# Two causal attention blocks with int8-weight feed-forward layers

A Trainium2 kernel in raw Bass, and a series of changes to it. Each change is traced through the code, then its result is given.

`project_a`, `attend_a` and `gather_a` compute a 16-head causal attention with a residual, `ffn` a quantised linear layer, and `pick_b` with `windows_b` a second attention over 128-token windows plus 32 picked keys. Each engine runs its own block, and semaphores with running counts order the engines. In `windows_b` PE fills PSUM banks 4 and 5 in turn with projections, turned probabilities and turned values, numbered by `t_index`, and ScalarE empties them: `t_ready` counts banks filled and `t_taken` banks emptied, 13 (`NTI`) per step with `ahead`. Both counters open at 7 (`TC`), and the first projection uses the offset `first` to match. Scores use banks 0 to 3, counted by `s_ready` and `s_taken`, and weighted values use banks 6 and 7.

## The inputs

The reference program's inputs, by name, type and shape:

~~~text
L0_attn_a_x: float32 [2, 1024, 128]
L0_attn_a_W: float32 [384, 128]
L0_attn_a_b: float32 [384]
L0_attn_b_norm_w: float32 [128]
L0_attn_b_w_q: float32 [128, 1024]
L0_attn_b_w_k: float32 [128, 1024]
L0_attn_b_w_v: float32 [128, 1024]
L0_attn_b_w_out: float32 [1024, 128]
L0_attn_b_scorer_w: float32 [128, 1]
L0_attn_b_scorer_b: float32 [1]
L0_ffn_weight_q: int8 [128, 128]
L0_ffn_weight_scale: float32 [128]
L0_ffn_bias: float32 [128]
~~~

## The kernel

This version passes the check below. Parts that the changes do not touch are left out, as marked.

~~~python
from contextlib import ExitStack
import concourse.bass as bass
from concourse import mybir
F32 = mybir.dt.float32
BF16 = mybir.dt.bfloat16
I32 = mybir.dt.int32
U32 = mybir.dt.uint32
ALU = mybir.AluOpType
ACT = mybir.ActivationFunctionType
X = mybir.AxisListType.X
P = 128
BATCH, SEQ, DIM = 2, 1024, 128
TILES = SEQ // P
NT = BATCH * TILES
BANK = 512
HEADS_A, HD_A = 16, 8
QUAD = 4
GROUPS = HEADS_A // QUAD
PARTS = 3
ROWS = PARTS * PARTS * HD_A
MROWS = ROWS + PARTS
BIG = -1.0e30
MAGIC = 1.5 * 2.0 ** 23
HEADS_B, HD_B = 16, 64
PAIRS = HEADS_B // 2
PICKED = 32
KEYS = P + PICKED
MAX_UNITS = []
# ... lines 29 to 31 left out
MAX_SLOTS = len(MAX_UNITS) + 1
PROB_GROUPS = []
# ... lines 34 to 38 left out
PROB_UNITS = []
for _g, (_c, _j, _lo, _w, _n) in enumerate(PROB_GROUPS):
    PROB_UNITS += [(_g, h, _n) for h in range(0, QUAD, _n)]
NG, NU = len(PROB_GROUPS), len(PROB_UNITS)
DIAG = [_j * P >= BANK * _c for _c, _j, *_ in PROB_GROUPS]
UNITS_OF = [[u for u, x in enumerate(PROB_UNITS) if x[0] == g] for g in range(NG)]
MASKED = [u for u, x in enumerate(PROB_UNITS) if DIAG[x[0]]]
PROB_SLOTS = NU // 2
SCORE_BANKS = 3
# ... lines 48 to 52 left out
def make_identity(pool, tile, made):
    pool.memset(tile[:], 0.0).then_inc(made, 1)
    pool.wait_ge(made, 1)
    pool.affine_select(out=tile[:], in_=tile[:], compare_op=ALU.not_equal, fill=1.0, base=0,
                       pattern=[[-1, P]], channel_multiplier=1).then_inc(made, 1)
def over(ap, shape):
    return ap.to_broadcast(shape)
class Chain:
# ... lines 61 to 66 left out
def build(nc, x, w, b, norm_w, w_q, w_k, w_v, w_out, scorer_w, scorer_b, ffn_w, ffn_s, ffn_b, out):
    xv = x.rearrange("b (t p) c -> p b t c", p=P)
    q_dram = nc.dram_tensor("q_dram", [PARTS, P, BATCH, SEQ], BF16, kind="Internal").ap()
    k_dram = nc.dram_tensor("k_dram", [PARTS, PARTS, P, BATCH, SEQ], BF16, kind="Internal").ap()
    v_dram = nc.dram_tensor("v_dram", [BATCH, GROUPS, P, TILES * QUAD * 32], F32, kind="Internal").ap()
    o_dram = nc.dram_tensor("o_dram", [BATCH, GROUPS, P, SEQ], F32, kind="Internal").ap()
    with ExitStack() as whole:
        def keep(name, shape, dt):
            return whole.enter_context(nc.sbuf_tensor(name, shape, dt))
        PS = whole.enter_context(nc.psum_tensor("PS", [P, 8, BANK], F32))
# ... lines 77 to 86 left out
def project_a(nc, PS, xs, ident, identb, causal, xv, w, b, q_dram, k_dram, v_dram):
    with ExitStack() as ctx:
        def sb(name, shape, dt):
            return ctx.enter_context(nc.sbuf_tensor(name, shape, dt))
        def sem(name):
            return ctx.enter_context(nc.semaphore(name))
# ... lines 93 to 119 left out
        def _(sp):
            for i in range(BATCH):
                sp.dma_start(xs[:, i], xv[:, i]).then_inc(x_in[i], 16)
            sp.dma_start(wsb[:], w.rearrange("(r p) c -> p r c", p=P)).then_inc(w_in, 16)
            for r in range(2):
                sp.dma_start(bcol[:, r:r + 1], b[P * r:P * (r + 1)].rearrange("(h d) -> d h", d=HD_A)[:, :, None],
                             allow_slow_non_contiguous=True).then_inc(w_in, 16)
            sp.dma_start(bvrow[:], over(b[2 * P:3 * P][None], [P, P])).then_inc(w_in, 16)
            for i in range(BATCH):
                sp.wait_ge(hi_made[0], 2 * (i + 1))
                sp.wait_ge(lo_made[0], i + 1)
                sp.dma_start(q_dram[:, :, i].rearrange("c p t -> p c t"), parts[:, 0, :, i]).then_inc(parts_out, 16)
                sp.wait_ge(hi_made[1], 2 * (i + 1))
                sp.wait_ge(lo_made[1], i + 1)
                for a in range(PARTS):
                    sp.dma_start(k_dram[a, :, :, i].rearrange("c p t -> p c t"),
                                 over(parts[:, 1, a, i][:, None], [P, PARTS, SEQ])).then_inc(parts_out, 16)
                sp.wait_ge(v_taken, TILES * (i + 1))
                sp.dma_start(v_dram[i].rearrange("g p n -> p g n"),
                             va[:, i].rearrange("p g j h d -> p g (j h d)")).then_inc(v_out, 16)
            sp.wait_ge(parts_out, 16 * 8)
            sp.wait_ge(v_out, 32)
        @block.gpsimd
        def _(pool):
            make_identity(pool, ident, id_made)
            make_identity(pool, identb, idb_made)
            pool.memset(causal[:], 0.0).then_inc(causal_made, 1)
            pool.wait_ge(causal_made, 1)
            pool.affine_select(out=causal[:], in_=causal[:], compare_op=ALU.is_ge, fill=BIG, base=0,
                               pattern=[[-1, P]], channel_multiplier=1).then_inc(causal_made, 1)
            pool.memset(va[:], 0.0).then_inc(va_made, 1)
            pool.wait_ge(va_made, 1)
            pool.memset(va[:, :, :, :, :, HD_A:HD_A + 1], 1.0).then_inc(va_made, 1)
            for i in range(BATCH):
                pool.wait_ge(hi_made[1], 2 * i + 1)
                pool.tensor_tensor(rest[:, 1, i], qk[:, 1, i], parts[:, 1, 0, i], ALU.subtract).then_inc(rest_made[1], 1)
                pool.wait_ge(rest_made[1], i + 1)
                pool.wait_ge(hi_made[1], 2 * i + 2)
                pool.tensor_tensor(parts[:, 1, 2, i], rest[:, 1, i], parts[:, 1, 1, i], ALU.subtract).then_inc(lo_made[1], 1)
# ... lines 159 to 185 left out
        def _(act):
# ... lines 187 to 194 left out
            for i in range(BATCH):
                for k in range(2):
                    act.wait_ge(hT_ready, 2 * i + k + 1)
                    act.activation(hT[:, i, BANK * k:BANK * (k + 1)], PS[:, 1 + 2 * i + k, :], ACT.Copy).then_inc(hT_copied, 1)
            for i in range(BATCH):
                for k in range(2):
# ... lines 201 to 203 left out
                for side, taken in ((1, k_taken), (0, q_taken)):
                    act.wait_ge(taken, 2 * (i + 1))
                    act.activation(parts[:, side, 0, i], qk[:, side, i], ACT.Copy).then_inc(hi_made[side], 1)
                for side in (1, 0):
                    act.wait_ge(rest_made[side], i + 1)
                    act.activation(parts[:, side, 1, i], rest[:, side, i], ACT.Copy).then_inc(hi_made[side], 1)
        @block.tensor
        def _(pe):
            pe.wait_ge(w_in, 64)
            pe.wait_ge(id_made, 2)
            for r in range(3):
# ... lines 215 to 223 left out
            for i in range(BATCH):
                for k in range(2):
# ... lines 226 to 235 left out
                    mm.then_inc(v_ready, 1)
def layer_norm(dve, chain, src, xc, sq, dst, st, i, centred, squared, varied, rooted, normed):
    chain(dve.tensor_reduce(st[0], src, X, ALU.add))
    chain(dve.tensor_scalar(st[1], st[0], 1.0 / DIM, None, ALU.mult))
    dve.tensor_tensor(xc, src, over(st[1][:, :, None], [P, TILES, DIM]), ALU.subtract).then_inc(centred, 1)
    dve.wait_ge(squared, i + 1)
    chain(dve.tensor_reduce(st[3], sq, X, ALU.add))
    dve.tensor_scalar(st[2], st[3], 1.0 / DIM, 1e-5, ALU.mult, ALU.add).then_inc(varied, 1)
    dve.wait_ge(rooted, i + 1)
    chain(dve.reciprocal(st[0], st[2]))
    dve.tensor_tensor(dst, xc, over(st[0][:, :, None], [P, TILES, DIM]), ALU.mult).then_inc(normed, 1)
def layer_norm_act(act, xc, sq, var, i, centred, squared, varied, rooted):
    act.wait_ge(centred, i + 1)
# ... lines 249 to 251 left out
def attend_a(nc, PS, ident, identb, causal, q_dram, k_dram, v_dram, o_dram):
    with ExitStack() as ctx:
        def sb(name, shape, dt):
            return ctx.enter_context(nc.sbuf_tensor(name, shape, dt))
        def sem(name):
            return ctx.enter_context(nc.semaphore(name))
# ... lines 258 to 279 left out
        CREDIT = SCORE_BANKS
        MCREDIT = 2
        LOADS = (PARTS + 1) * 16
# ... lines 283 to 293 left out
        def _(sp):
            load_stacks(sp, 0, 0, q1, k1, max_loaded[0])
            sp.wait_ge(ones_made, 1)
            load_stacks(sp, 0, 0, q2, k2, prob_loaded[0])
            load_v(sp, 0, 0)
            load_stacks(sp, 0, 1, q1, k1, max_loaded[1])
            def step(i, par, more_max, more_prob):
                q = i * 2 + par
                sp.wait_ge(parts_ready, q + 1)
                for h in range(QUAD):
                    n = PARTS * TILES
                    sp.dma_start(q2[ROWS:MROWS, par, h], nT[n * h:n * (h + 1), par]).then_inc(rows_loaded[par], 16)
                if more_max:
                    sp.wait_ge(max_scored, q * MAX_SLOTS + MAX_SLOTS)
                    sp.sem_inc(sp_met, 1)
                    load_stacks(sp, i + 1, par, q1, k1, max_loaded[par])
                if more_prob:
                    sp.wait_ge(summed, q * NG)
                    sp.sem_inc(sp_met, 1)
                    load_stacks(sp, i + par, 1 - par, q2, k2, prob_loaded[1 - par])
                    load_v(sp, i + par, 1 - par)
                for c in range(2):
                    sp.wait_ge(o_copied, q * 2 + c + 1)
                    sp.sem_inc(sp_met, 1)
                    sp.dma_start(o_dram[par, bass.ds(i, 1), :, BANK * c:BANK * (c + 1)].rearrange("g p n -> p (g n)"),
                                 ob[:, c]).then_inc(o_out[c], 16)
# ... lines 320 to 327 left out
        def _(pool):
            pool.memset(k2[64:96], 1.0).then_inc(ones_made, 1)
            zero = pool.to_reg(0.0)
            def step(i, par):
                for n, u in enumerate(MASKED):
                    g, h0, nh = PROB_UNITS[u]
                    w = PROB_GROUPS[g][3]
                    s = (NU * par + u) % PROB_SLOTS
                    pool.wait_ge(exped, i * (2 * NU) + NU * par + u + 1 + CREDIT)
                    pool.sem_inc(pool_met, 1)
                    v = probs[:, s, 0:nh * w].rearrange("p (h w) -> p h w", h=nh)[:, :, 0:P]
                    pool.affine_select(out=v, in_=v, compare_op=ALU.is_ge, fill=zero, base=0,
                                       pattern=[[0, nh], [1, P]], channel_multiplier=-1).then_inc(masked, 1)
            with pool.Fori(0, GROUPS - 1) as i:
                step(i, 0)
                step(i, 1)
            step(GROUPS - 1, 0)
            step(GROUPS - 1, 1)
        @block.vector
        def _(dve):
            dve.sem_inc(max_drained, MCREDIT)
            def maxima(i, par):
                q = i * 2 + par
                for k, (t, h0, nh) in enumerate(MAX_UNITS):
# ... lines 352 to 359 left out
                    dve.wait_ge(max_scored, q * MAX_SLOTS + k + 1)
                    dve.tensor_reduce(neg[:, par, h0:h0 + nh, t], src, X, ALU.max, negate=True).then_inc(max_drained, 1)
                dve.wait_ge(max_drained, q * MAX_SLOTS + MAX_SLOTS - 1 + MCREDIT)
                np_ = nparts[:, par]
# ... lines 364 to 366 left out
                dve.wait_ge(neg_chain, q * 4 + 2)
                dve.tensor_copy(np_[:, :, 1], nrest[:, par]).then_inc(neg_chain, 1)
                dve.wait_ge(neg_chain, q * 4 + 3)
                dve.tensor_tensor(np_[:, :, 2], nrest[:, par], np_[:, :, 1], ALU.subtract).then_inc(neg_chain, 1)
                s = (MAX_SLOTS * par + MAX_SLOTS - 1) % 2
                dve.wait_ge(max_scored, q * MAX_SLOTS + MAX_SLOTS)
                dve.wait_ge(rows_loaded[par], i * 64)
                dve.tensor_copy(nT[:, par], PS[0:96, 2 * s, 0:P // 2].bitcast(BF16)).then_inc(parts_ready, 1)
                dve.wait_ge(parts_ready, q + 1)
                dve.sem_inc(max_drained, 1)
            maxima(0, 0)
            with dve.Fori(0, GROUPS - 1) as i:
                maxima(i, 1)
# ... lines 380 to 382 left out
        def _(act):
            act.sem_inc(exped, CREDIT)
            def step(i, par):
                q = i * 2 + par
                for u, (g, h0, nh) in enumerate(PROB_UNITS):
                    w = PROB_GROUPS[g][3]
                    at = NU * par + u
                    if at >= PROB_SLOTS:
                        act.wait_ge(summed, i * (2 * NG) + NG * ((at - PROB_SLOTS) // NU) + PROB_UNITS[(at - PROB_SLOTS) % NU][0] + 1)
                    else:
                        act.wait_ge(summed, i * (2 * NG))
                    act.wait_ge(scored, i * (2 * NU) + at + 1)
                    act.activation(probs[:, at % PROB_SLOTS, 0:nh * w], PS[:, 4 + at % SCORE_BANKS, 0:nh * w],
                                   ACT.Exp).then_inc(exped, 1)
                    if u == UNITS_OF[4][3]:
                        copy_out(i, par, 0)
                copy_out(i, par, 1)
            def copy_out(i, par, c):
                q = i * 2 + par
                act.wait_ge(o_out[c], q * 16)
                act.wait_ge(summed, q * NG + (4 if c == 0 else NG))
                act.activation(ob[:, c], PS[:, 7, :], ACT.Copy).then_inc(o_copied, 1)
            with act.Fori(0, GROUPS - 1) as i:
                step(i, 0)
# ... lines 407 to 410 left out
        def _(pe):
# ... lines 412 to 438 left out
            def score(i, par, u):
# ... lines 440 to 442 left out
                if u == 0:
                    pe.wait_ge(prob_loaded[par], (i + 1) * (LOADS + 16))
                    pe.wait_ge(rows_loaded[par], (i + 1) * 64)
                pe.wait_ge(exped, i * (2 * NU) + last_in_bank(at) + 1 + CREDIT)
                for n in range(nh):
# ... lines 448 to 450 left out
            def weigh(i, par, g):
# ... lines 452 to 460 left out
                for h in range(QUAD):
                    u = UNITS_OF[g][h // per]
                    s = (NU * par + u) % PROB_SLOTS
                    mm = pe.matmul(PS[32 * h:32 * (h + 1), 7, lo - BANK * c:BANK], vb[:, par, j, h],
                                   probs[:, s, (h % per) * w:(h % per + 1) * w], start=j == 0, stop=j == 4 * c + 3)
                mm.then_inc(summed, 1)
            def step(i, par, ahead):
                i1, par1 = (i, 1) if par == 0 else (i + 1, 0)
                todo = list(range(MAX_SLOTS)) if ahead else []
                share = len(todo) / (NG + 1)
                taken = 0
                for g in range(NG + 1):
                    while todo and taken < share * (g + 1):
                        maximum(i1, par1, todo.pop(0))
                        taken += 1
                    if g < NG:
                        for u in UNITS_OF[g]:
                            score(i, par, u)
                    if g:
                        weigh(i, par, g - 1)
# ... lines 481 to 487 left out
def gather_a(nc, PS, xs, ident, o_dram):
    with ExitStack() as ctx:
        def sb(name, shape, dt):
            return ctx.enter_context(nc.sbuf_tensor(name, shape, dt))
        def sem(name):
            return ctx.enter_context(nc.semaphore(name))
# ... lines 494 to 500 left out
        def _(sp):
            for i in range(BATCH):
                sp.dma_start(oT[:, i], o_dram[i].rearrange("g p n -> p g n")).then_inc(o_in[i], 16)
        @block.tensor
        def _(pe):
            for i in range(BATCH):
                pe.wait_ge(o_in[i], 16)
                for t in range(TILES):
                    n = i * TILES + t
                    if n >= 8:
                        pe.wait_ge(scaled, n - 7)
                    for g in range(GROUPS):
                        mm = pe.transpose(PS[:, n % 8, P * g:P * (g + 1)], oT[:, i, g, P * t:P * (t + 1)], ident[:])
                    mm.then_inc(turned, 1)
        @block.vector
        def _(dve):
            for n in range(NT):
                bank = PS[:, n % 8, :].rearrange("p (h d) -> p h d", d=32)
                dve.wait_ge(turned, n + 1)
                dve.reciprocal(inv[:, n], bank[:, :, HD_A]).then_inc(inverted, 1)
                dve.wait_ge(inverted, n + 1)
                dve.tensor_tensor(y[:, n // TILES, n % TILES].rearrange("p (h d) -> p h d", d=HD_A), bank[:, :, 0:HD_A],
                                  over(inv[:, n, :, None], [P, HEADS_A, HD_A]), ALU.mult).then_inc(scaled, 1)
        @block.gpsimd
        def _(pool):
            for n in range(NT):
                pool.wait_ge(scaled, n + 1)
                i, t = n // TILES, n % TILES
                pool.tensor_tensor(xs[:, i, t], xs[:, i, t], y[:, i, t], ALU.add).then_inc(added, 1)
def ffn(nc, PS, xs, identb, wq, ws, wb, out):
    with ExitStack() as ctx:
        def sb(name, shape, dt):
            return ctx.enter_context(nc.sbuf_tensor(name + ("_2" if out is not None else "_1"), shape, dt))
        def sem(name):
            return ctx.enter_context(nc.semaphore(name + ("_2" if out is not None else "_1")))
        shape = [P, BATCH, TILES, DIM]
        w64 = sb("w64", [P, P, 2], I32)
        wbf = sb("wbf", [P, P], BF16)
        wqT = sb("wqT", [P, P], BF16)
        wsrow = sb("wsrow", [P, P], F32)
        brow = sb("brow", [P, P], F32)
        xc, sq, xn = sb("fxc", shape, F32), sb("fsq", shape, F32), sb("fxn", shape, F32)
        st = sb("fst", [P, 4, BATCH, TILES], F32)
# ... lines 544 to 551 left out
        divided, clipped, rounded = sem("divided"), sem("clipped"), sem("rounded")
        turned, copied, multiplied, rescaled = sem("fturned"), sem("fcopied"), sem("multiplied"), sem("rescaled")
        biased, weighted, added, stored = sem("biased"), sem("weighted"), sem("fadded"), sem("fstored")
        block = ctx.enter_context(nc.Block())
        @block.sync
        def _(sp):
            sp.dma_start(w64[:].rearrange("p c w -> p (c w)"), wq.bitcast(I32)).then_inc(w_in, 16)
            sp.dma_start(wsrow[:], over(ws[None], [P, P])).then_inc(w_in, 16)
            sp.dma_start(brow[:], over(wb[None], [P, P])).then_inc(w_in, 16)
            if out is not None:
                for i in range(BATCH):
                    sp.wait_ge(added, i + 1)
                    sp.dma_start(out[:, i], xs[:, i]).then_inc(stored, 16)
                sp.wait_ge(stored, 16 * BATCH)
        @block.vector
        def _(dve):
            chain = Chain(dve, dve_chain)
            for i in range(BATCH):
                layer_norm(dve, chain, xs[:, i], xc[:, i], sq[:, i], xn[:, i], [st[:, k, i] for k in range(4)],
                           i, centred, squared, varied, rooted, normed)
                dve.wait_ge(normed, i + 1)
                chain(dve.tensor_reduce(amax[:, 0, i], xn[:, i], X, ALU.max, apply_absolute_value=True))
                chain(dve.tensor_scalar(amax[:, 2, i], amax[:, 0, i], 1e-6, 1.0 / 127.0, ALU.max, ALU.mult))
                chain(dve.reciprocal(amax[:, 3, i], amax[:, 2, i]))
                dve.tensor_tensor(xc[:, i], xn[:, i], over(amax[:, 3, i, :, None], [P, TILES, DIM]), ALU.mult).then_inc(divided, 1)
                dve.wait_ge(clipped, i + 1)
                dve.tensor_scalar(xq[:, i], xc[:, i], MAGIC, MAGIC, ALU.add, ALU.subtract).then_inc(rounded, 1)
            for i in range(BATCH):
                dve.wait_ge(w_in, 48)
                dve.wait_ge(rescaled, TILES * (i + 1))
                dve.tensor_tensor(xn[:, i], acc[:, i], over(wsrow[:, None], [P, TILES, P]), ALU.mult).then_inc(weighted, 1)
                dve.wait_ge(weighted, i + 1)
                dve.wait_ge(biased, i + 1)
                dve.tensor_tensor(xs[:, i], xs[:, i], xn[:, i], ALU.add).then_inc(added, 1)
        @block.gpsimd
        def _(pool):
            for i in range(BATCH):
                pool.wait_ge(divided, i + 1)
                pool.tensor_scalar(xc[:, i], xc[:, i], 127.0, -128.0, ALU.min, ALU.max).then_inc(clipped, 1)
            for i in range(BATCH):
                pool.wait_ge(w_in, 48)
                pool.tensor_tensor(xs[:, i], xs[:, i], over(brow[:, None], [P, TILES, P]), ALU.add).then_inc(biased, 1)
        @block.scalar
        def _(act):
            act.wait_ge(w_in, 48)
            act.activation(wbf[:], w64[:, :, 0], ACT.Copy).then_inc(w_cast, 1)
            for i in range(BATCH):
                layer_norm_act(act, xc[:, i], sq[:, i], st[:, 2, i], i, centred, squared, varied, rooted)
                if i == 0:
                    act.wait_ge(w_turned, 1)
                    act.activation(wqT[:], PS[:, 6, 0:P // 2].bitcast(BF16), ACT.Copy).then_inc(w_copied, 1)
            for i in range(BATCH):
                act.wait_ge(turned, i + 1)
                act.activation(xqT[:, i], PS[:, i].bitcast(BF16), ACT.Copy).then_inc(copied, 1)
                for t in range(TILES):
                    if t % 4 == 0:
                        act.wait_ge(multiplied, 2 * i + t // 4 + 1)
                    act.activation(acc[:, i, t], PS[:, 2 + 2 * i + t // 4, P * (t % 4):P * (t % 4 + 1)], ACT.Copy,
                                   scale=amax[:, 2, i, t:t + 1]).then_inc(rescaled, 1)
        @block.tensor
        def _(pe):
            pe.wait_ge(w_cast, 1)
            pe.transpose(PS[:, 6, 0:P // 2].bitcast(BF16), wbf[:], identb[:]).then_inc(w_turned, 1)
            for i in range(BATCH):
                pe.wait_ge(rounded, i + 1)
                for t in range(TILES):
                    mm = pe.transpose(PS[:, i, P // 2 * t:P // 2 * (t + 1)].bitcast(BF16), xq[:, i, t], identb[:])
                mm.then_inc(turned, 1)
            pe.wait_ge(w_copied, 1)
            for i in range(BATCH):
                pe.wait_ge(copied, i + 1)
                for t in range(TILES):
                    mm = pe.matmul(PS[:, 2 + 2 * i + t // 4, P * (t % 4):P * (t % 4 + 1)], xqT[:, i, P * t:P * (t + 1)], wqT[:],
                                   start=True, stop=True)
                    if t % 4 == 3:
                        mm.then_inc(multiplied, 1)
def attend_b(nc, PS, xs, ident, identb, causal, norm_w, w_q, w_k, w_v, w_out, scorer_w, scorer_b):
    with ExitStack() as ctx:
        def sb(name, shape, dt):
            return ctx.enter_context(nc.sbuf_tensor(name, shape, dt))
# ... lines 632 to 641 left out
def pick_b(nc, PS, xs, ident, causal, norm_w, w_q, w_k, w_v, w_out, scorer_w, scorer_b, wq, wk, wv, wo, hT, masks, kT, vg):
    with ExitStack() as ctx:
        def sb(name, shape, dt):
            return ctx.enter_context(nc.sbuf_tensor(name, shape, dt))
        def sem(name):
            return ctx.enter_context(nc.semaphore(name))
# ... lines 648 to 677 left out
        def _(sp):
            sp.dma_start(nw[:], norm_w[:, None], allow_slow_non_contiguous=True).then_inc(s_in, 16)
            sp.dma_start(scb[:], over(scorer_b[None], [BATCH, 1]), allow_slow_non_contiguous=True).then_inc(s_in, 16)
            sp.wait_ge(scw_zeroed, 1)
            for i in range(BATCH):
                sp.dma_start(scw[:, i, i:i + 1], scorer_w, allow_slow_non_contiguous=True).then_inc(s_in, 16)
            for dst, src in ((wk, w_k), (wv, w_v), (wq, w_q)):
                sp.dma_start(dst[:], src).then_inc(w_in, 16)
            sp.dma_start(wo[:], w_out.rearrange("(r p) n -> p r n", p=P)).then_inc(w_in, 16)
            sp.wait_ge(w_in, 64)
        @block.gpsimd
        def _(pool):
            pool.memset(scw[:], 0.0).then_inc(scw_zeroed, 1)
            pool.memset(vg[:], 0.0).then_inc(vg_zeroed, 1)
            pool.iota(token[:], [[P, TILES]], base=0, channel_multiplier=1, allow_small_or_imprecise_dtypes=True).then_inc(consts, 1)
            pool.memset(rows[:], 0.0).then_inc(consts, 1)
            pool.wait_ge(consts, 2)
            pool.affine_select(out=rows[:], in_=rows[:], compare_op=ALU.not_equal, fill=1.0, base=0,
                               pattern=[[-1, BATCH], [0, P]], channel_multiplier=1).then_inc(consts, 1)
            for i in range(BATCH):
                pool.tensor_copy(masks[:, i, :, 0:P], over(causal[:, None], [P, TILES, P])).then_inc(causal_copied, 1)
            for i in range(BATCH):
                pool.wait_ge(normed, i + 1)
                pool.tensor_tensor(xs[:, i], xs[:, i], xn[:, i], ALU.add).then_inc(summed, 1)
        @block.vector
        def _(dve):
            chain = Chain(dve, dve_chain)
            for i in range(BATCH):
# ... lines 706 to 711 left out
                chain(dve.reciprocal(st2[:, 0, i], st2[:, 2, i]))
                dve.tensor_tensor(hn[:, i], xn[:, i], over(st2[:, 0, i, :, None], [P, TILES, DIM]), ALU.mult).then_inc(rmsed, 1)
            dve.wait_ge(s_in, 64)
            dve.wait_ge(scored, 1)
# ... lines 716 to 728 left out
            for i in range(BATCH):
                at = over(picked[:, i][:, None], [P, TILES, PICKED])
                own = over(token[:, :, None], [P, TILES, PICKED])
                dve.tensor_tensor(onehot[:, i], at, own, ALU.is_equal).then_inc(onehots, 1)
                chain(dve.tensor_tensor(later[:, i], at, own, ALU.is_gt))
                dve.tensor_scalar(masks[:, i, :, P:KEYS], later[:, i], BIG, None, ALU.mult).then_inc(masked, 1)
            dve.wait_ge(kg_ready, 1)
            for i in range(BATCH):
                dve.tensor_copy(kT[:, i, :, P:KEYS], PS[:, 0].rearrange("p (r b g) -> p r b g", r=PAIRS, b=BATCH)[:, :, i]).then_inc(kg_copied, 1)
            dve.wait_ge(vg_zeroed, 1)
            for r in range(4):
                dve.memset(vg[32 * r:32 * (r + 1), :, :, r, HD_B:HD_B + 1], 1.0).then_inc(vg_copied, 1)
            for i in range(BATCH):
                dve.wait_ge(vg_ready, i + 1)
                for r in range(4):
                    src = PS[32 * r:32 * (r + 1), 2 + 2 * i:4 + 2 * i, :].rearrange("p b n -> p (b n)").rearrange(
                        "p (g r d) -> p g r d", g=HEADS_B // 4, r=4)[:, :, r]
                    dve.tensor_copy(vg[32 * r:32 * (r + 1), i, :, r, 0:HD_B], src).then_inc(vg_copied, 1)
        @block.scalar
        def _(act):
            for i in range(BATCH):
                layer_norm_act(act, xc[:, i], sq[:, i], st[:, 2, i], i, centred, squared, varied, rooted)
                act.wait_ge(normed, i + 1)
                act.activation(sq[:, i], xn[:, i], ACT.Square).then_inc(squared2, 1)
                act.wait_ge(varied2, i + 1)
                act.activation(st2[:, 2, i], st2[:, 2, i], ACT.Sqrt).then_inc(rooted2, 1)
            act.wait_ge(s_in, 64)
            for i in range(BATCH):
                for k in range(2):
                    act.wait_ge(turned, 2 * i + k + 1)
                    act.activation(hT[:, i, BANK * k:BANK * (k + 1)], PS[:, 2 * i + k, :], ACT.Copy, scale=nw[:, 0:1]).then_inc(copied, 1)
            for i in range(BATCH):
                act.wait_ge(gathered, i + 1)
                act.activation(hg[:, i], over(PS[:, 7, PICKED * i:PICKED * (i + 1)][:, None], [P, 4, PICKED]), ACT.Copy,
                               scale=nw[:, 0:1]).then_inc(hg_copied, 1)
        @block.tensor
        def _(pe):
# ... lines 766 to 788 left out
            pe.wait_ge(hg_copied, BATCH)
            pe.wait_ge(w_in, 64)
            for r in range(PAIRS):
                mm = pe.matmul(PS[:, 0, BATCH * PICKED * r:BATCH * PICKED * (r + 1)], wk[:, P * r:P * (r + 1)], hg[:, :, 0], start=True, stop=True)
# ... lines 793 to 800 left out
def windows_b(nc, PS, xs, ident, identb, wq, wk, wv, wo, hT, masks, kT, vg):
    with ExitStack() as ctx:
        def sb(name, shape, dt):
            return ctx.enter_context(nc.sbuf_tensor(name, shape, dt))
        def sem(name):
            return ctx.enter_context(nc.semaphore(name))
# ... lines 807 to 826 left out
        UNITS = [(0, 6), (6, 6), (12, 4)]
        T = {"q0": 0, "q1": 1, "k0": 2, "k1": 3, "v0": 4, "v1": 5, "pg": 6, "p0": 7, "p1": 8, "p2": 9, "p3": 10, "o0": 11, "o1": 12}
        NTI = len(T)
        NO = 5
        OC = 1
        TC = NTI - 6
        def t_index(i, par, name, first=False):
            n = (i * 2 + par) * NTI + T[name] + (TC if first else 0)
            if T[name] < 6:
                return n
            return n + (NTI - 6 if isinstance(i, int) and (i, par) == (TILES - 1, 1) else NTI)
        def t_bank(par, name, first=False):
            return 4 + t_index(0, par, name, first) % 2
        @block.sync
        def _(sp):
            def load(i, par):
                sp.dma_start(hw[:, par], hT[:, par, bass.ds(i * P, P)]).then_inc(h_in[par], 16)
                sp.dma_start(mw[:, par], masks[:, par, bass.ds(i, 1)].rearrange("p o k -> p (o k)")).then_inc(m_in[par], 16)
            load(0, 0)
            load(0, 1)
            def step(i):
                for par in range(2):
                    sp.wait_ge(t_ready, (i * 2 + par + 1) * NTI)
                    sp.sem_inc(sp_met, 1)
                    sp.wait_ge(s_ready, (i * 2 + par) * 3 + 3)
                    sp.sem_inc(sp_met, 1)
                    load(i + 1, par)
            with sp.Fori(0, TILES - 1) as i:
                step(i)
        @block.gpsimd
        def _(pool):
            pool.memset(vw[:, :, :, HD_B:HD_B + 1], 1.0).then_inc(v_ones, 1)
        @block.vector
        def _(dve):
            dve.sem_inc(o_taken, OC)
            def softmax(i, par, u):
                n = (i * 2 + par) * 3 + u
                h0, nh = UNITS[u]
                s = 2 * ((3 * par + u) % 2)
                per = nh // 2
                full = PS[:, s:s + 2, 0:KEYS * per].rearrange("p b (h k) -> p b h k", h=per)
                mx = nmax[:, par, h0:h0 + nh].rearrange("p (h b) -> p b h", b=2)
                dve.wait_ge(s_ready, n + 1)
                dve.tensor_reduce(mx, full, X, ALU.max).then_inc(s_maxed, 1)
                if u == 0:
                    dve.wait_ge(t_ready, (i * 2 + par) * NTI)
                dve.wait_ge(s_maxed, n + 1)
                for b in range(2):
                    ins = dve.tensor_tensor(pr[:, par, h0 + b:h0 + nh:2], full[:, b], over(mx[:, b][:, :, None], [P, per, KEYS]),
                                            ALU.subtract)
                ins.then_inc(s_taken, 1)
            def values(i, par, g):
                n = i * 2 + par
                bank = PS[:, 6 + (NO * par + g) % 2, 0:4 * (HD_B + 1)].rearrange("p (h d) -> p h d", h=4)
                dve.wait_ge(o_ready, n * NO + g + 1)
                dve.reciprocal(inv[:, par, 4 * g:4 * g + 4], bank[:, :, HD_B]).then_inc(o_inv, 1)
                if g == 0:
                    dve.wait_ge(t_ready, n * NTI + NTI)
                dve.wait_ge(o_inv, n * 4 + g + 1)
                dve.tensor_tensor(o[:, 4 * g:4 * g + 4], bank[:, :, 0:HD_B], over(inv[:, par, 4 * g:4 * g + 4, None], [P, 4, HD_B]),
# ... lines 887 to 892 left out
            def step(i, par, ahead):
                i1, par1 = (i, 1) if par == 0 else (i + 1, 0)
                for g in range(4):
                    values(i, par, g)
                if ahead:
                    softmax(i1, par1, 0)
                    softmax(i1, par1, 1)
                output(i, par)
                if ahead:
                    softmax(i1, par1, 2)
# ... lines 903 to 905 left out
                step(i, 0, True)
                step(i, 1, True)
            step(TILES - 1, 0, True)
            step(TILES - 1, 1, False)
        @block.scalar
        def _(act):
            act.sem_inc(t_taken, TC)
            def take(i, par, name, first=False):
                n = i * 2 + par
                bank = PS[:, t_bank(par, name, first), :]
                four = bank.rearrange("p (r t) -> p r t", r=4)
                act.wait_ge(t_ready, t_index(i, par, name, first) + 1)
                k = int(name[-1]) if name != "pg" else 0
                if name[0] == "q":
                    if k == 0:
                        act.wait_ge(s_ready, n * 3)
                    ins = act.activation(qT[:, par, 4 * k:4 * k + 4], four, ACT.Copy, scale=float(HD_B) ** -0.5)
                elif name[0] == "k":
# ... lines 924 to 931 left out
                else:
                    ins = act.activation(oT[:, 4 * k:4 * k + 4], four, ACT.Copy)
                ins.then_inc(t_taken, 1)
            def exponential(i, par, u):
                n = (i * 2 + par) * 3 + u
                h0, nh = UNITS[u]
                act.wait_ge(s_taken, n + 1)
                v = pr[:, par, h0:h0 + nh, 0:P]
                act.activation(v, v, ACT.Exp).then_inc(exped, 1)
                if u == 2:
                    act.activation(prg[:, par], pr[:, par, :, P:KEYS], ACT.Exp).then_inc(exped, 1)
            def step(i, par, ahead):
                i1, par1 = (i, 1) if par == 0 else (i + 1, 0)
                if ahead:
                    for name in ("q0", "q1", "k0", "k1", "v0", "v1"):
                        take(i1, par1, name)
                for name in ("pg", "p0", "p1", "p2", "p3"):
                    take(i, par, name)
                if ahead:
                    exponential(i1, par1, 0)
                    exponential(i1, par1, 1)
                take(i, par, "o0")
                take(i, par, "o1")
                if ahead:
                    exponential(i1, par1, 2)
            for name in ("q0", "q1", "k0", "k1", "v0", "v1"):
                take(0, 0, name, first=True)
            for u in range(3):
                exponential(0, 0, u)
            with act.Fori(0, TILES - 1) as i:
                step(i, 0, True)
                step(i, 1, True)
            step(TILES - 1, 0, True)
            step(TILES - 1, 1, False)
        @block.tensor
        def _(pe):
            pe.sem_inc(t_ready, TC)
            def item(i, par, name, first=False):
                pe.wait_ge(t_taken, t_index(i, par, name, first) - 1)
                return PS[:, t_bank(par, name, first), :]
            def project(i, par, first=False):
                pe.wait_ge(h_in[par], (i + 1) * 16)
                for name, w in (("q", wq), ("k", wk)):
                    for k in range(2):
                        bank = item(i, par, f"{name}{k}", first)
                        for r in range(4):
                            c = P * (4 * k + r)
                            mm = pe.matmul(bank[:, P * r:P * (r + 1)], w[:, c:c + P], hw[:, par], start=True, stop=True)
                        mm.then_inc(t_ready, 1)
                for k in range(2):
                    bank = item(i, par, f"v{k}", first)
                    pe.matmul(bank, hw[:, par], wv[:, BANK * k:BANK * (k + 1)], start=True, stop=True).then_inc(t_ready, 1)
            def scores(i, par, u, first=False, free=False):
                n = (i * 2 + par) * 3 + u
                h0, nh = UNITS[u]
                s = 2 * ((3 * par + u) % 2)
                if u == 0:
                    pe.wait_ge(t_taken, t_index(i, par, "k1", first) + 1)
                    pe.wait_ge(m_in[par], (i + 1) * 16)
                if not free:
                    pe.wait_ge(s_taken, n - 1)
                per = nh // 2
                for k in range(per):
                    for b in range(2):
                        lo = HD_B * b
                        pe.matmul(PS[:, s + b, KEYS * k:KEYS * (k + 1)], qT[lo:lo + HD_B, par, h0 // 2 + k],
                                  kT[lo:lo + HD_B, par, h0 // 2 + k], start=k == 0, stop=False, skip_group_check=True)
                for b in range(2):
                    mm = pe.matmul(PS[:, s + b, 0:KEYS * per], identb[:], over(mw[:, par][:, None], [P, per, KEYS]),
                                   start=False, stop=True, skip_group_check=True)
                mm.then_inc(s_ready, 1)
            def turn_probs(i, par, name):
                bank = item(i, par, name)
                if name == "pg":
                    pe.wait_ge(exped, (i * 2 + par) * 4 + 4)
                for r in range(4):
# ... lines 1008 to 1011 left out
                    mm = pe.transpose(bank[:, P * r:P * (r + 1)], src, ident[:])
                mm.then_inc(t_ready, 1)
            def weigh(i, par, g):
                n = i * 2 + par
                bank = PS[:, 6 + (NO * par + g) % 2, 0:4 * (HD_B + 1)]
                pe.wait_ge(o_taken, n * NO + g - 1 + OC)
                pe.wait_ge(t_taken, t_index(i, par, f"p{g}") + 1)
                pe.matmul(bank, pgT[:, g], vg[:, par, g].rearrange("p h d -> p (h d)"), start=True, stop=False, skip_group_check=True)
                for r in range(4):
# ... lines 1021 to 1024 left out
            def turn_values(i, par, k):
# ... lines 1026 to 1028 left out
                for r in range(4):
                    e = 2 * (4 * k + r)
                    mm = pe.transpose(bank[:, P * r:P * (r + 1)], o[:, e:e + 2].rearrange("p h d -> p (h d)"), ident[:])
                mm.then_inc(t_ready, 1)
            def output(i, par):
                n = i * 2 + par
                pe.wait_ge(t_taken, t_index(i, par, "o1") + 1)
                bank = PS[:, 6 + (NO * par + 4) % 2, 0:DIM]
                pe.wait_ge(o_taken, n * NO + 4 - 1 + OC)
# ... lines 1038 to 1040 left out
            def step(i, par, ahead):
                i1, par1 = (i, 1) if par == 0 else (i + 1, 0)
                if ahead:
                    project(i1, par1)
                turn_probs(i, par, "pg")
                turn_probs(i, par, "p0")
                turn_probs(i, par, "p1")
                weigh(i, par, 0)
                turn_probs(i, par, "p2")
                weigh(i, par, 1)
                turn_probs(i, par, "p3")
                weigh(i, par, 2)
                weigh(i, par, 3)
                if ahead:
                    scores(i1, par1, 0)
                    scores(i1, par1, 1)
                turn_values(i, par, 0)
                turn_values(i, par, 1)
                output(i, par)
                if ahead:
                    scores(i1, par1, 2)
            pe.wait_ge(v_ones, 1)
            project(0, 0, first=True)
            for u in range(3):
                scores(0, 0, u, first=True, free=u < 2)
            with pe.Fori(0, TILES - 1) as i:
                step(i, 0, True)
                step(i, 1, True)
            step(TILES - 1, 0, True)
            step(TILES - 1, 1, False)
_INS = ["L0_attn_a_x", "L0_attn_a_W", "L0_attn_a_b", "L0_attn_b_norm_w", "L0_attn_b_w_q", "L0_attn_b_w_k", "L0_attn_b_w_v",
        "L0_attn_b_w_out", "L0_attn_b_scorer_w", "L0_attn_b_scorer_b", "L0_ffn_weight_q", "L0_ffn_weight_scale",
        "L0_ffn_bias"]
def kernel(**inputs):
    import numpy as _np
    import concourse.bacc as _bacc
    from concourse import mybir as _mybir
    from concourse.bass_utils import run_bass_kernel_spmd as _run
    nc = _bacc.Bacc("TRN2", target_bir_lowering=False, num_devices=1)
    arrays, args = {}, []
    for name in _INS:
        a = _np.ascontiguousarray(inputs[name])
        if a.dtype.kind in "iu":
            a = a.astype(_np.int64)
        arrays[f"in_{name}_dram"] = a
        args.append(nc.dram_tensor(f"in_{name}_dram", a.shape, _mybir.dt.from_np(a.dtype), kind="ExternalInput").ap())
    args.append(nc.dram_tensor("out_dram", (BATCH, SEQ, DIM), F32, kind="ExternalOutput").ap())
    build(nc, *args)
    return _run(nc, [arrays], core_ids=[0]).results[0]["out_dram"]
~~~

## The check

Each version is built for the chip and then run in the instruction-level simulator with its race detector on. The run must end, and the outputs must be finite and agree with the reference within bounds. A version can fail by a data race (a PSUM bank conflict among them), a semaphore race, a deadlock, NaN or inf, wrong values, a read of memory that it has not written, or a refusal by the build. The simulator fills memory that was never written with NaN and refuses most reads of bytes that still belong to an earlier tile.

## Change 1, to the kernel above

~~~diff
--- before.py
+++ after.py
@@ -3,7 +3,7 @@
 from concourse import mybir
 F32 = mybir.dt.float32
 BF16 = mybir.dt.bfloat16
-I32 = mybir.dt.int32
+I8 = mybir.dt.int8
 U32 = mybir.dt.uint32
 ALU = mybir.AluOpType
 ACT = mybir.ActivationFunctionType
@@ -370,7 +370,10 @@
                 dve.tensor_tensor(np_[:, :, 2], nrest[:, par], np_[:, :, 1], ALU.subtract).then_inc(neg_chain, 1)
                 s = (MAX_SLOTS * par + MAX_SLOTS - 1) % 2
                 dve.wait_ge(max_scored, q * MAX_SLOTS + MAX_SLOTS)
-                dve.wait_ge(rows_loaded[par], i * 64)
+                if par == 0:
+                    dve.wait_ge(rows_loaded[0], i * 64)
+                else:
+                    dve.wait_ge(rows_loaded[1], i * 64)
                 dve.tensor_copy(nT[:, par], PS[0:96, 2 * s, 0:P // 2].bitcast(BF16)).then_inc(parts_ready, 1)
                 dve.wait_ge(parts_ready, q + 1)
                 dve.sem_inc(max_drained, 1)
@@ -534,7 +537,7 @@
         def sem(name):
             return ctx.enter_context(nc.semaphore(name + ("_2" if out is not None else "_1")))
         shape = [P, BATCH, TILES, DIM]
-        w64 = sb("w64", [P, P, 2], I32)
+        w8 = sb("w8", [P, P], I8)
         wbf = sb("wbf", [P, P], BF16)
         wqT = sb("wqT", [P, P], BF16)
         wsrow = sb("wsrow", [P, P], F32)
@@ -555,7 +558,7 @@
         block = ctx.enter_context(nc.Block())
         @block.sync
         def _(sp):
-            sp.dma_start(w64[:].rearrange("p c w -> p (c w)"), wq.bitcast(I32)).then_inc(w_in, 16)
+            sp.dma_start(w8[:], wq).then_inc(w_in, 16)
             sp.dma_start(wsrow[:], over(ws[None], [P, P])).then_inc(w_in, 16)
             sp.dma_start(brow[:], over(wb[None], [P, P])).then_inc(w_in, 16)
             if out is not None:
@@ -594,7 +597,7 @@
         @block.scalar
         def _(act):
             act.wait_ge(w_in, 48)
-            act.activation(wbf[:], w64[:, :, 0], ACT.Copy).then_inc(w_cast, 1)
+            act.activation(wbf[:], w8[:], ACT.Copy).then_inc(w_cast, 1)
             for i in range(BATCH):
                 layer_norm_act(act, xc[:, i], sq[:, i], st[:, 2, i], i, centred, squared, varied, rooted)
                 if i == 0:
@@ -847,7 +850,6 @@
             def step(i):
                 for par in range(2):
                     sp.wait_ge(t_ready, (i * 2 + par + 1) * NTI)
-                    sp.sem_inc(sp_met, 1)
                     sp.wait_ge(s_ready, (i * 2 + par) * 3 + 3)
                     sp.sem_inc(sp_met, 1)
                     load(i + 1, par)
@@ -1080,8 +1082,6 @@
     arrays, args = {}, []
     for name in _INS:
         a = _np.ascontiguousarray(inputs[name])
-        if a.dtype.kind in "iu":
-            a = a.astype(_np.int64)
         arrays[f"in_{name}_dram"] = a
         args.append(nc.dram_tensor(f"in_{name}_dram", a.shape, _mybir.dt.from_np(a.dtype), kind="ExternalInput").ap())
     args.append(nc.dram_tensor("out_dram", (BATCH, SEQ, DIM), F32, kind="ExternalOutput").ap())
~~~

The FFN weight keeps its own integer type and is loaded as bytes into `w8`, the `rows_loaded` wait in `maxima` is written as two branches, and one `sp_met` increment between two waits in `windows_b` is dropped. Two things are to be checked: whether `w8` receives exactly the values and layout of `wq`, and whether `load(i + 1, par)` starts only after both the `t_ready` and `s_ready` counts are met.

`wq` has 128 rows of 128 elements; the old tile `[P, P, 2]` kept each 64-bit element as two words and used word 0. Without the `astype`, `_mybir.dt.from_np(a.dtype)` declares the array's own one-byte type, so `sp.dma_start(w8[:], wq)` moves 128 bytes per partition between equal dtypes, and element (p, c) lands at (p, c). ScalarE starts behind `act.wait_ge(w_in, 48)`, three DMAs of 16, and every integer from -128 to 127 is exact in bfloat16. `w8` thus carries what word 0 carried.

In `windows_b`, SP meets the `t_ready` wait, then the `s_ready` wait, then `load(i + 1, par)`, in one stream; the issuing sequencer waits before it dispatches a DMA. For `i` = 0 and `par` = 0 the counts are 13 = 7 + 6, so `project(0, 0)` has read `hw[:, 0]`, and 3, so `scores` has read `mw[:, 0]`. The dropped `sem_inc` only added to a count and held nothing. In `maxima`, `par` is a Python number, so exactly one branch emits its wait, on `rows_loaded[par]`.

Verdict: it passes the check.

Result: the version passed the check.

## Change 2, on top of change 1

~~~diff
--- before.py
+++ after.py
@@ -300,6 +300,8 @@
             def step(i, par, more_max, more_prob):
                 q = i * 2 + par
                 sp.wait_ge(parts_ready, q + 1)
+                if par == 0:
+                    sp.wait_ge(summed, i * (2 * NG))
                 for h in range(QUAD):
                     n = PARTS * TILES
                     sp.dma_start(q2[ROWS:MROWS, par, h], nT[n * h:n * (h + 1), par]).then_inc(rows_loaded[par], 16)
@@ -834,10 +836,7 @@
         OC = 1
         TC = NTI - 6
         def t_index(i, par, name, first=False):
-            n = (i * 2 + par) * NTI + T[name] + (TC if first else 0)
-            if T[name] < 6:
-                return n
-            return n + (NTI - 6 if isinstance(i, int) and (i, par) == (TILES - 1, 1) else NTI)
+            return (i * 2 + par) * NTI + T[name] + (NTI if T[name] >= 6 else 0) + (TC if first else 0)
         def t_bank(par, name, first=False):
             return 4 + t_index(0, par, name, first) % 2
         @block.sync
@@ -865,16 +864,22 @@
                 n = (i * 2 + par) * 3 + u
                 h0, nh = UNITS[u]
                 s = 2 * ((3 * par + u) % 2)
+                if nh == 6:
+                    src = PS[:, s:s + 2, 0:3 * KEYS].rearrange("p b (h k) -> p b h k", h=3)
+                    parts = [(src[:, b], h0 + 3 * b, 3) for b in range(2)]
+                    full, cut = src, lambda a: a.rearrange("p (b h) k -> p b h k", b=2)
+                else:
+                    full = PS[:, s:s + 2, 0:2 * KEYS].rearrange("p b (h k) -> p b h k", h=2)
+                b = 2
                 per = nh // 2
-                full = PS[:, s:s + 2, 0:KEYS * per].rearrange("p b (h k) -> p b h k", h=per)
-                mx = nmax[:, par, h0:h0 + nh].rearrange("p (h b) -> p b h", b=2)
                 dve.wait_ge(s_ready, n + 1)
-                dve.tensor_reduce(mx, full, X, ALU.max).then_inc(s_maxed, 1)
+                dve.tensor_reduce(nmax[:, par, h0:h0 + nh].rearrange("p (b h) -> p b h", b=b), full, X, ALU.max).then_inc(s_maxed, 1)
                 if u == 0:
                     dve.wait_ge(t_ready, (i * 2 + par) * NTI)
                 dve.wait_ge(s_maxed, n + 1)
-                for b in range(2):
-                    ins = dve.tensor_tensor(pr[:, par, h0 + b:h0 + nh:2], full[:, b], over(mx[:, b][:, :, None], [P, per, KEYS]),
+                for k in range(b):
+                    hs = h0 + per * k
+                    ins = dve.tensor_tensor(pr[:, par, hs:hs + per], full[:, k], over(nmax[:, par, hs:hs + per, None], [P, per, KEYS]),
                                             ALU.subtract)
                 ins.then_inc(s_taken, 1)
             def values(i, par, g):
@@ -993,12 +998,12 @@
                 if not free:
                     pe.wait_ge(s_taken, n - 1)
                 per = nh // 2
-                for k in range(per):
-                    for b in range(2):
-                        lo = HD_B * b
-                        pe.matmul(PS[:, s + b, KEYS * k:KEYS * (k + 1)], qT[lo:lo + HD_B, par, h0 // 2 + k],
-                                  kT[lo:lo + HD_B, par, h0 // 2 + k], start=k == 0, stop=False, skip_group_check=True)
                 for b in range(2):
+                    for k in range(per):
+                        h = h0 + per * b + k
+                        rr, lo = h // 2, HD_B * (h % 2)
+                        pe.matmul(PS[:, s + b, KEYS * k:KEYS * (k + 1)], qT[lo:lo + HD_B, par, rr], kT[lo:lo + HD_B, par, rr],
+                                  start=k == 0, stop=False, skip_group_check=True)
                     mm = pe.matmul(PS[:, s + b, 0:KEYS * per], identb[:], over(mw[:, par][:, None], [P, per, KEYS]),
                                    start=False, stop=True, skip_group_check=True)
                 mm.then_inc(s_ready, 1)
~~~

The change adds a `summed` wait before the row loads, gives `t_index` one formula for every step, and places consecutive heads in each score bank. Two things are to be checked: whether the `t_index` values in `step(TILES - 1, 1, False)` match the counts that `t_ready` and `t_taken` reach, and whether `scores` and `softmax` assign the same head to each region of `PS`, `nmax` and `pr`.

`t_ready` opens at 7, the first `project` adds 6, and each of the fifteen steps with `ahead` adds 13, giving 208; `t_taken` ends there too. In `step(TILES - 1, 1, False)` no `project` runs, so `pg` is index 208, but the new formula gives 15 * 13 + 6 + 13 = 214. `item` would await `t_taken` 213 and `take` would await `t_ready` 215, both standing at 208: a deadlock in the last step.

In `scores`, region `k` of bank `s + b` holds head `h0 + per * b + k`, and `softmax` uses the same consecutive heads in `nmax` and `pr`, so the labels agree.

The writes do not hold, and already in `scores(0, 0, 0)` ahead of the loop. Head 0 has `lo` = 0 and head 1 has `lo` = 64, so two successive matmuls use different row tiles, and both write `PS[:, 0]`, 160 columns each, with no wait between. The Trainium skill's page "PSUM — Partial Sum Buffer" forbids this at the same time in one bank and quadrant. The earlier loop kept one `lo` per bank. This collision comes long before the deadlock.

Verdict: it fails with a data race.

Result: the version failed with a data race.

~~~text
PsumBankConflict: PSUM bank conflict (core 0): PE WRITE(PS) and the earlier PE WRITE(PS) both use PSUM bank 0, partitions 0-31, and nothing orders them: the earlier instruction is PE instruction #1625 and engine PE is only synchronized with PE instructions through #1622. PSUM collision: two Tensor Engine matmuls from different row tiles (stationary operands at SBUF partitions 0 and 64, tiling mode 64x128) write the same PSUM bank quadrant (partitions 0-127 and 0-127) without ordering. The PE array runs different row tiles of one tiling mode concurrently; on trn2 this is NRT error 1004 (PSUM_COLLISION) at 4 or more fp32 columns per matmul and silently wrong sums at 1-2 columns. Order the two with a semaphore wait, or put them on different banks. (neuron-cc's scheduler fences such pairs, in a pass concourse does not run; Tile serializes the accesses to each PSUM bank.)
[cut]
~~~

## Change 3, on top of change 1

~~~diff
--- before.py
+++ after.py
@@ -300,6 +300,8 @@
             def step(i, par, more_max, more_prob):
                 q = i * 2 + par
                 sp.wait_ge(parts_ready, q + 1)
+                if par == 0:
+                    sp.wait_ge(summed, i * (2 * NG))
                 for h in range(QUAD):
                     n = PARTS * TILES
                     sp.dma_start(q2[ROWS:MROWS, par, h], nT[n * h:n * (h + 1), par]).then_inc(rows_loaded[par], 16)
@@ -699,6 +701,9 @@
                                pattern=[[-1, BATCH], [0, P]], channel_multiplier=1).then_inc(consts, 1)
             for i in range(BATCH):
                 pool.tensor_copy(masks[:, i, :, 0:P], over(causal[:, None], [P, TILES, P])).then_inc(causal_copied, 1)
+            pool.wait_ge(vg_zeroed, 1)
+            for r in range(4):
+                pool.memset(vg[32 * r:32 * (r + 1), :, :, r, HD_B:HD_B + 1], 1.0).then_inc(vg_zeroed, 1)
             for i in range(BATCH):
                 pool.wait_ge(normed, i + 1)
                 pool.tensor_tensor(xs[:, i], xs[:, i], xn[:, i], ALU.add).then_inc(summed, 1)
@@ -738,9 +743,7 @@
             dve.wait_ge(kg_ready, 1)
             for i in range(BATCH):
                 dve.tensor_copy(kT[:, i, :, P:KEYS], PS[:, 0].rearrange("p (r b g) -> p r b g", r=PAIRS, b=BATCH)[:, :, i]).then_inc(kg_copied, 1)
-            dve.wait_ge(vg_zeroed, 1)
-            for r in range(4):
-                dve.memset(vg[32 * r:32 * (r + 1), :, :, r, HD_B:HD_B + 1], 1.0).then_inc(vg_copied, 1)
+            dve.wait_ge(vg_zeroed, 5)
             for i in range(BATCH):
                 dve.wait_ge(vg_ready, i + 1)
                 for r in range(4):
~~~

The change adds a `summed` wait before the row loads and moves the four memsets of ones in `vg` from the vector engine to GpSimd, counted on `vg_zeroed` instead of `vg_copied`. Two things are to be checked: whether `vg_zeroed` orders the zero fill, the ones and the vector copies into `vg`, and whether every wait on `vg_copied` matches the increments that `vg_copied` receives.

`pool.memset(vg[:], 0.0)` raises `vg_zeroed` to 1, `pool.wait_ge(vg_zeroed, 1)` holds the ones behind it, four memsets bring the count to 5, and `dve.wait_ge(vg_zeroed, 5)` holds the copies. The accesses to `vg` are ordered. Just before the new wait, however, stand two `pool.tensor_copy(masks[:, i, :, 0:P], ...)`, counted on `causal_copied`, which the new wait does not cover.

The Trainium skill's page "GPSIMD Engine Reference" says that consecutive Pool instructions are no barrier: each Q7 core goes on when its own share is done. Shares are sixteen partitions per core, counted within the instruction. The copy for `i` = 1 spans 128 partitions, so core 2 writes partitions 32 to 47. The memset for `r` = 1 starts at partition 32, so core 0 writes those same partitions. For `r` = 0 the cores coincide; for `r` = 1 core 0 may run while core 2 still copies. The bytes differ, yet two cores writing one group of sixteen partitions at once can corrupt data or hang the engine.

`vg_copied` drops from twelve increments to eight, but its copies come well after this race.

Verdict: it fails with a data race.

Result: the version failed with a data race.

~~~text
RaceCondition: Serialization hazard (Pool instruction with Q7 core 2 writing SBUF partitions 32-47 then Pool instruction with Q7 core 0 writing SBUF partitions 32-47): the earlier instruction is Pool instruction #221 and engine Pool is only synchronized with Pool instructions through #218 when the current instruction issues; two Q7 cores both reading, or both writing, the same 16 SBUF partitions at the same time can corrupt data and hang the Pool engine (seen on trn2 hardware). Make the Pool engine wait for the earlier instruction's completion before it issues the current one.
Earlier instruction:
I-3700 :  PL TensorCopy out=[dt.bfloat16@masks_set+1280:[[2560, 128], [160, 8], [1, 128]]] in=[dt.bfloat16@causal_set:[[128, 128], [0, 8], [1, 128]]]  update:S[causal_copied]++1
Current instruction:
[cut]
~~~

## Change 4, on top of change 1

~~~diff
--- before.py
+++ after.py
@@ -300,6 +300,8 @@
             def step(i, par, more_max, more_prob):
                 q = i * 2 + par
                 sp.wait_ge(parts_ready, q + 1)
+                if par == 0:
+                    sp.wait_ge(summed, i * (2 * NG))
                 for h in range(QUAD):
                     n = PARTS * TILES
                     sp.dma_start(q2[ROWS:MROWS, par, h], nT[n * h:n * (h + 1), par]).then_inc(rows_loaded[par], 16)
@@ -370,10 +372,7 @@
                 dve.tensor_tensor(np_[:, :, 2], nrest[:, par], np_[:, :, 1], ALU.subtract).then_inc(neg_chain, 1)
                 s = (MAX_SLOTS * par + MAX_SLOTS - 1) % 2
                 dve.wait_ge(max_scored, q * MAX_SLOTS + MAX_SLOTS)
-                if par == 0:
-                    dve.wait_ge(rows_loaded[0], i * 64)
-                else:
-                    dve.wait_ge(rows_loaded[1], i * 64)
+                dve.wait_ge(rows_loaded[par], i * 64)
                 dve.tensor_copy(nT[:, par], PS[0:96, 2 * s, 0:P // 2].bitcast(BF16)).then_inc(parts_ready, 1)
                 dve.wait_ge(parts_ready, q + 1)
                 dve.sem_inc(max_drained, 1)
~~~

The change adds a `summed` wait before the row loads of even steps in `attend_a` and writes the two-branch `rows_loaded` wait in `maxima` as one indexed wait. Two things are to be checked: whether `summed` can reach `i * (2 * NG)` without work that needs the rows still to be loaded, and whether `nT[:, par]` is overwritten only after the earlier loads from it have finished.

For `par` = 0 the new wait asks `summed` for 2 * `i` * `NG`, which is `NG` groups from each of the steps (0, 0) to (i - 1, 1). Their scores await `rows_loaded[par]` of at most `i` * 64, filled by row loads of earlier SP steps, so none needs the rows of (i, 0). SP's step for (i - 1, 1) also ends on `sp.wait_ge(o_copied, q * 2 + c + 1)` with `q` = 2i - 1 and `c` = 1. The copy behind it is held in `copy_out` by `summed` at `q * NG + NG`, the same 2 * `i` * `NG`. The count is therefore there already, and at `i` = 0 it is zero.

One step's rows are `QUAD` = 4 DMAs of 16, or 64 on `rows_loaded[par]`. Before `dve.tensor_copy(nT[:, par], ...)`, `maxima` awaits `i * 64`, the full total of the earlier steps of that `par`. The next four loads start only behind `sp.wait_ge(parts_ready, q + 1)`, which this same copy raises, so no newer DMA can fill the count. `par` is a Python number, so the index selects the semaphore that the branch named. Every earlier load has left `nT[:, par]`.

Verdict: it passes the check.

Result: the version passed the check.

## Change 5, on top of change 1

~~~diff
--- before.py
+++ after.py
@@ -300,6 +300,8 @@
             def step(i, par, more_max, more_prob):
                 q = i * 2 + par
                 sp.wait_ge(parts_ready, q + 1)
+                if par == 0:
+                    sp.wait_ge(summed, i * (2 * NG))
                 for h in range(QUAD):
                     n = PARTS * TILES
                     sp.dma_start(q2[ROWS:MROWS, par, h], nT[n * h:n * (h + 1), par]).then_inc(rows_loaded[par], 16)
@@ -911,12 +913,11 @@
             step(TILES - 1, 1, False)
         @block.scalar
         def _(act):
-            act.sem_inc(t_taken, TC)
-            def take(i, par, name, first=False):
+            def take(i, par, name):
                 n = i * 2 + par
-                bank = PS[:, t_bank(par, name, first), :]
+                bank = PS[:, t_bank(par, name), :]
                 four = bank.rearrange("p (r t) -> p r t", r=4)
-                act.wait_ge(t_ready, t_index(i, par, name, first) + 1)
+                act.wait_ge(t_ready, t_index(i, par, name) + 1)
                 k = int(name[-1]) if name != "pg" else 0
                 if name[0] == "q":
                     if k == 0:
@@ -957,7 +958,8 @@
                 if ahead:
                     exponential(i1, par1, 2)
             for name in ("q0", "q1", "k0", "k1", "v0", "v1"):
-                take(0, 0, name, first=True)
+                take(0, 0, name)
+            act.sem_inc(t_taken, NTI - 6)
             for u in range(3):
                 exponential(0, 0, u)
             with act.Fori(0, TILES - 1) as i:
~~~

The change adds a `summed` wait before the row loads and, on the scalar engine, drops the `first` offset from `take` and moves the standalone `t_taken` increment behind the first six takes. Two things are to be checked: whether those six takes read the `PS` banks that `project(0, 0, first=True)` has already filled, and whether `t_taken` tells `item` only of banks already emptied.

`pe.sem_inc(t_ready, TC)` still raises `t_ready` to 7 before any matmul of `project`. Without the offset the six opening takes await 1 to 6, which that 7 alone meets. They read banks 4 and 5 in turn as earlier phases left them, while `project(0, 0, first=True)` gives `q0` index 7 and bank 5. The takes hold no projection. Stale data in banks 4 and 5 is legal to read here, where `PS` is one tensor for all phases, so this fault would show only when outputs are compared.

`item(0, 0, "q0", True)` awaits `t_taken` at 7 - 1 = 6. Six activations add 1 each on completion, and behind them `act.sem_inc(t_taken, NTI - 6)` adds 7. The Trainium skill's page "PSUM — Partial Sum Buffer" says that a semaphore op runs on the sequencer, which waits only until earlier instructions are dispatched. The 7 can arrive with the takes still in flight.

The wait for 6 can thus be met by the six takes, or by the 7 without them. In the second case PE can write bank 5 while ScalarE still reads it. PE's first wait on `t_taken` has two possible sources, which is a semaphore race.

Verdict: it fails with a semaphore race.

Result: the version failed with a semaphore race.

~~~text
SemaphoreRace: PE (I-4469) waits for semaphore $217 t_taken >= 6, which can be met by Activation (I-4231) (incremented it to 1), Activation (I-4233) (incremented it to 2), Activation (I-4235) (incremented it to 3), Activation (I-4237) (incremented it to 4), Activation (I-4239) (incremented it to 5), Activation (I-4241) (incremented it to 6) and also by Activation (I-4242) (incremented it to 13): on hardware the wait may pass after either.
~~~

## Change 6, on top of change 1

~~~diff
--- before.py
+++ after.py
@@ -300,6 +300,8 @@
             def step(i, par, more_max, more_prob):
                 q = i * 2 + par
                 sp.wait_ge(parts_ready, q + 1)
+                if par == 0:
+                    sp.wait_ge(summed, i * (2 * NG))
                 for h in range(QUAD):
                     n = PARTS * TILES
                     sp.dma_start(q2[ROWS:MROWS, par, h], nT[n * h:n * (h + 1), par]).then_inc(rows_loaded[par], 16)
@@ -957,7 +959,8 @@
                 if ahead:
                     exponential(i1, par1, 2)
             for name in ("q0", "q1", "k0", "k1", "v0", "v1"):
-                take(0, 0, name, first=True)
+                take(0, 0, name)
+            act.sem_inc(t_taken, NTI - 6)
             for u in range(3):
                 exponential(0, 0, u)
             with act.Fori(0, TILES - 1) as i:
@@ -967,10 +970,10 @@
             step(TILES - 1, 1, False)
         @block.tensor
         def _(pe):
-            pe.sem_inc(t_ready, TC)
             def item(i, par, name, first=False):
-                pe.wait_ge(t_taken, t_index(i, par, name, first) - 1)
-                return PS[:, t_bank(par, name, first), :]
+                if not first:
+                    pe.wait_ge(t_taken, t_index(i, par, name) - 1)
+                return PS[:, t_bank(par, name), :]
             def project(i, par, first=False):
                 pe.wait_ge(h_in[par], (i + 1) * 16)
                 for name, w in (("q", wq), ("k", wk)):
~~~

The change adds a `summed` wait before the row loads, drops the opening `t_ready` increment and the `first` offset in `item` and the first takes, and adds a `t_taken` increment after those takes. Two things are to be checked: whether `t_ready` reaches every count that later `take` calls await, and whether the sum of `t_taken` increments lets `item` reuse a bank only once it is emptied.

`project(0, 0, first=True)` now raises `t_ready` from 0 to 6, which meets the opening takes' waits of 1 to 6. Every later count is 7 short: `take(0, 1, "q0")` awaits 13 + 1 = 14, while `project(0, 1)` brings only 7 to 12. That is a fault of its own, but it belongs to the loop.

Inside the opening `project`, `item` with `first` no longer waits, and the banks follow indices 0 to 5: `q0` in bank 4, `q1` in 5, `k0` in 4 again. `take(0, 0, "q0")` starts at `t_ready` 1 and reads all 512 columns of bank 4. PE runs on through `q1` and writes `k0` into bank 4 without awaiting `t_taken`. The read is ordered behind the four `q0` matmuls, but not against the four of `k0`. Two engines may not use one PSUM bank and quadrant at once; the read can return wrong data, and `start=True` replaces the `q0` sums.

`t_taken` sums to 7 + 6 + 7 = 20, of which 14 are standalone, so `item(0, 1, "q0")`, asking 12, proves no take either. The race in the opening `project` comes first.

Verdict: it fails with a data race.

Result: the version failed with a data race.

~~~text
PsumBankConflict: PSUM bank conflict (core 0): Activation READ(PS) and the earlier PE WRITE(PS) both use PSUM bank 4, partitions 0-31, and nothing orders them: the earlier instruction is PE instruction #1618 and engine Activation is only synchronized with PE instructions through #1610. Two engines may not access one 2048-byte PSUM bank within the same 32-partition quadrant at the same time, reads included and whether or not their bytes overlap (here partitions 0-127 on PE and 0-127 on Activation): the bank is one single-ported RAM per partition and the hardware does not arbitrate. On trn2 the NEFF runs to completion and NRT reports TRAINIUM_NC_ERROR_TYPE_PSUM_COLLISION (NRT_EXEC_COMPLETED_WITH_ERR, code 1004), a colliding read can return corrupted data and a colliding Activation or DVE write is mostly dropped; measured for every pairing of a PE write, an Activation read or write and a DVE read or write in one block, clean across quadrants and across banks. Order the two with a semaphore wait, or put them on different banks. (neuron-cc's scheduler fences such pairs, in a pass concourse does not run; Tile serializes the accesses to each PSUM bank.)
[cut]
~~~

## Change 7, on top of change 1

~~~diff
--- before.py
+++ after.py
@@ -300,6 +300,8 @@
             def step(i, par, more_max, more_prob):
                 q = i * 2 + par
                 sp.wait_ge(parts_ready, q + 1)
+                if par == 0:
+                    sp.wait_ge(summed, i * (2 * NG))
                 for h in range(QUAD):
                     n = PARTS * TILES
                     sp.dma_start(q2[ROWS:MROWS, par, h], nT[n * h:n * (h + 1), par]).then_inc(rows_loaded[par], 16)
@@ -981,24 +983,24 @@
                             mm = pe.matmul(bank[:, P * r:P * (r + 1)], w[:, c:c + P], hw[:, par], start=True, stop=True)
                         mm.then_inc(t_ready, 1)
                 for k in range(2):
-                    bank = item(i, par, f"v{k}", first)
+                    bank = item(i, par, f"v{k}")
                     pe.matmul(bank, hw[:, par], wv[:, BANK * k:BANK * (k + 1)], start=True, stop=True).then_inc(t_ready, 1)
-            def scores(i, par, u, first=False, free=False):
+            def scores(i, par, u, first=False):
                 n = (i * 2 + par) * 3 + u
                 h0, nh = UNITS[u]
                 s = 2 * ((3 * par + u) % 2)
                 if u == 0:
-                    pe.wait_ge(t_taken, t_index(i, par, "k1", first) + 1)
+                    pe.wait_ge(t_taken, t_index(i, par, "k1") + 1)
                     pe.wait_ge(m_in[par], (i + 1) * 16)
-                if not free:
+                if not first:
                     pe.wait_ge(s_taken, n - 1)
                 per = nh // 2
-                for k in range(per):
-                    for b in range(2):
-                        lo = HD_B * b
-                        pe.matmul(PS[:, s + b, KEYS * k:KEYS * (k + 1)], qT[lo:lo + HD_B, par, h0 // 2 + k],
-                                  kT[lo:lo + HD_B, par, h0 // 2 + k], start=k == 0, stop=False, skip_group_check=True)
                 for b in range(2):
+                    for k in range(per):
+                        h = h0 + per * b + k
+                        rr, lo = h // 2, HD_B * (h % 2)
+                        pe.matmul(PS[:, s + b, KEYS * k:KEYS * (k + 1)], qT[lo:lo + HD_B, par, rr], kT[lo:lo + HD_B, par, rr],
+                                  start=k == 0, stop=False, skip_group_check=True)
                     mm = pe.matmul(PS[:, s + b, 0:KEYS * per], identb[:], over(mw[:, par][:, None], [P, per, KEYS]),
                                    start=False, stop=True, skip_group_check=True)
                 mm.then_inc(s_ready, 1)
@@ -1063,8 +1065,9 @@
                     scores(i1, par1, 2)
             pe.wait_ge(v_ones, 1)
             project(0, 0, first=True)
+            pe.sem_inc(t_ready, NTI - 6)
             for u in range(3):
-                scores(0, 0, u, first=True, free=u < 2)
+                scores(0, 0, u, first=u < 2)
             with pe.Fori(0, TILES - 1) as i:
                 step(i, 0, True)
                 step(i, 1, True)
~~~

The change adds a `summed` wait before the row loads, drops the `first` offset for `v0`, `v1` and the `k1` wait, adds a `t_ready` increment after the first `project`, and reorders heads in `scores`. Two things are to be checked: whether the tensor engine's opening banks and counts agree with `take`, and whether `softmax` reads each head from where `scores` puts it in `PS`.

`pe.sem_inc(t_ready, TC)` adds 7, the first `project` 6, and the new `pe.sem_inc(t_ready, NTI - 6)` another 7. For `i` = 0 and `par` = 0 SP awaits 13, which 7 and six finished items meet. A semaphore op runs on the sequencer once earlier matmuls are dispatched, and the strictest wait before it is that of `k1`, `t_taken` 9, which proves only `q0` and `q1`. So 7 + 2 + 7 = 16 meets the wait too, with `k0` to `v1` unfinished: a semaphore race. The load itself is spared by `s_ready` 3, since matmuls complete in order. The surplus is not harmless, for `take(0, 1, "q0")` awaits 14 and 20 covers it.

`v0`, now index 4, also overwrites `k1` in bank 4, but the take of `k1` stands behind that of `k0`, and SP's wait needs neither.

At the second place, bank 0 receives heads 0, 1, 2, while `softmax` stores it as heads 0, 2, 4. Heads 0 and 1 also write that bank from different row tiles. Both faults follow the surplus increment in PE's program.

Verdict: it fails with a semaphore race.

Result: the version failed with a semaphore race.

~~~text
SemaphoreRace: SP (I-5328) waits for semaphore $216 t_ready >= 13, which can be met by PE (I-4465) (incremented it to 7), PE (I-4472) (incremented it to 8), PE (I-4477) (incremented it to 9), PE (I-4482) (incremented it to 10), PE (I-4487) (incremented it to 11), PE (I-4489) (incremented it to 12), PE (I-4491) (incremented it to 13) and also by PE (I-4465) (incremented it to 7), PE (I-4472) (incremented it to 8), PE (I-4477) (incremented it to 9), PE (I-4492) (incremented it to 20): on hardware the wait may pass after either.
~~~
